# A change to a kernel

A Trainium2 kernel in Tile for eight cores. Each change is traced through the code before it is run; then its result is given, and at the end why.

## The inputs

From the reference program:

~~~python
kernel_name = 'mk_flamingo_gated_d2_seqx_r4_c59b8e'
~~~

The reference program's inputs, by name, type and shape, before any split over the cores:

~~~text
x: bfloat16 [8, 256, 256]
ctx_1024: bfloat16 [8, 77, 256]
g_xattn: bfloat16 [2]
g_ffn: bfloat16 [2]
L0_ffn_W_r: bfloat16 [256, 256]
L0_ffn_W_k: bfloat16 [256, 256]
L0_ffn_W_v: bfloat16 [256, 256]
L0_ffn_mu_r: bfloat16 [256]
L0_ffn_mu_k: bfloat16 [256]
L1_xattn_w_q: bfloat16 [256, 256]
L1_xattn_b_q: bfloat16 [256]
L1_xattn_w_kv: bfloat16 [256, 512]
L1_xattn_b_kv: bfloat16 [512]
L1_xattn_w_out: bfloat16 [256, 256]
L1_xattn_b_out: bfloat16 [256]
L1_ffn_Wg: bfloat16 [8, 256]
L1_ffn_W1: bfloat16 [8, 1024, 256]
L1_ffn_b1: bfloat16 [8, 1024]
L1_ffn_Wo: bfloat16 [256, 512]
L1_ffn_bo: bfloat16 [256]
~~~

## The kernel

This version passes the check below.

~~~python
from contextlib import ExitStack
from concourse import mybir
from concourse.kernels.custom_comms.operand import get_peer_info
from concourse.libnrt import PhysicalAddress, logical_to_physical_core_id
BF = mybir.dt.bfloat16
F32 = mybir.dt.float32
ALU = mybir.AluOpType
ACT = mybir.ActivationFunctionType
AX = mybir.AxisListType
ET = mybir.EngineType
AB = (2, 4, 6)
PAD = -3e38
KCH = 116
CH_HEADS = ((0, 2), (1, 3), (3, 2), (4, 2))
def input_shard_spec():
    s = ("core_a", "core_b", "hbm")
    return {"x": (s, None, None), "ctx_1024": (s, None, None)}
def kernel(tc, ins, outs):
    nc = tc.nc
    out = outs[0]
    V, S, P, T = nc.vector, nc.scalar, nc.gpsimd, nc.tensor
    with ExitStack() as es:
        cp = es.enter_context(tc.sbuf_pool(name="const", bufs=1))
        wp = es.enter_context(tc.sbuf_pool(name="work", bufs=2))
        pp = es.enter_context(tc.psum_pool(name="ps", bufs=1))
        def big(shape, b, dt=F32, name="big"):
            return pp.tile(shape, dt, name=f"{name}{b}", tag=f"big{b}", bufs=3)
        tp = [pp.tile([128, 8, 128], BF, name=f"tp{b}", tag=f"tp{b}", bufs=1) for b in range(2)]
        tpf = [t[:].rearrange("p a b -> p (a b)").bitcast(F32).rearrange("p (a b) -> p a b", b=128) for t in tp]
        def tpp(n, b):
            return tp[b][:, 0:n, :]
        def keep_warm(cols, n, b):
            for _ in range(n):
                T.matmul(tpf[b][:, 0 : cols // 128], ident[:],
                         ident[:].unsqueeze(1).to_broadcast([128, cols // 128, 128]), start=True, stop=True)
        def warm(t, cols):
            n = cols // 128
            T.matmul(t[:, 0:n, :], ident[:], ident[:].unsqueeze(1).to_broadcast([128, n, 128]), start=True, stop=True)
        man = ExitStack()
        man.enter_context(tc.manual_schedule(engines={ET.Pool, ET.DVE, ET.Activation, ET.PE}))
        x = cp.tile([128, 2, 256], BF, name="x")
        ctxn = cp.tile([77, 256], BF, name="ctxn")
        g4 = cp.tile([128, 4], BF, name="g4")
        vecs = cp.tile([128, 128], BF, name="vecs")
        vmu = cp.tile([6, 128], BF, name="vmu")
        rows = cp.tile([1, 512], BF, name="rows")
        wq = cp.tile([128, 2, 3, 128], BF, name="wq")
        bqr = cp.tile([3, 128], BF, name="bqr")
        wkv = cp.tile([128, 2, 512], BF, name="wkv")
        wout = cp.tile([128, 2, 256], BF, name="wout")
        boB = cp.tile([128, 256], BF, name="boB")
        WrT = cp.tile([128, 2, 256], BF, name="WrT")
        WkT = cp.tile([128, 2, 256], BF, name="WkT")
        WvT = cp.tile([128, 2, 256], BF, name="WvT")
        WoT = cp.tile([128, 4, 256], BF, name="WoT")
        W1T = [cp.tile([128, 2, 1024], BF, name=f"W1T{e}") for e in range(8)]
        every = [cp.tile([128, 7, 256], BF, name=f"every{b}") for b in range(2)]
        yo = [cp.tile([128, 256], BF, name=f"yo{b}") for b in range(2)]
        ident = cp.tile([128, 128], BF, name="ident")
        mask = cp.tile([128, 6], BF, name="mask")
        maskv = cp.tile([128, 4, 6], BF, name="maskv")
        dum = cp.tile([1, 1], F32, name="dum")
        mhalf = cp.tile([128, 1], F32, name="mhalf")
        ones = cp.tile([1, 128], BF, name="ones")
        sel3 = cp.tile([3, 3, 128], BF, name="sel3")
        xn2T = cp.tile([128, 2, 257], BF, name="xn2T")
        sts = [cp.tile([128, 9], F32, name=f"sts{b}") for b in range(2)]
        qa = [cp.tile([128, 3, 128], BF, name=f"qa{b}") for b in range(2)]
        mpad = [cp.tile([128, 3, 128], BF, name=f"mpad{b}") for b in range(2)]
        Kblk = cp.tile([128, 3, 4 * KCH], BF, name="Kblk")
        Vblk = cp.tile([KCH, 12, 3, 17], BF, name="Vblk")
        Lpad = cp.tile([128, 2, 14], F32, name="Lpad")
        V.memset(dum[:], 0.0)
        V.memset(ident[:], 1.0)
        V.memset(mask[:], 0.25)
        V.memset(maskv[:], 1.0)
        for b in range(2):
            V.memset(sts[b][:, 6:8], 0.0)
            V.memset(sts[b][:, 8:9], 256 * 1e-5)
        V.memset(mhalf[:], -0.5)
        V.memset(ones[:], 1.0)
        V.memset(xn2T[:, :, 0:1], 0.0)
        V.memset(wq[:, :, 2, 64:96], 0.0)
        V.memset(wq[:, :, :, 96:128], 0.0)
        V.memset(bqr[:], 0.0)
        xin = ins["x"][0].rearrange("(b p) d -> p b d", p=128)
        nc.sync.dma_start(out=x[:, 0, :], in_=xin[:, 0, :])
        S.dma_start(out=ctxn[:], in_=ins["ctx_1024"][0])
        nc.sync.dma_start(out=x[:, 1, :], in_=xin[:, 1, :])
        S.dma_start(out=vmu[0:2, :], in_=ins["L0_ffn_mu_r"][:].rearrange("(a b) -> a b", b=128))
        S.dma_start(out=vmu[2:4, :], in_=ins["L0_ffn_mu_k"][:].rearrange("(a b) -> a b", b=128))
        S.activation(dum[:], dum[:], ACT.Gelu)
        S.dma_start(out=wkv[:], in_=ins["L1_xattn_w_kv"][:, :].rearrange("(c p) n -> p c n", p=128))
        nc.sync.dma_start(out=vmu[4:6, :], in_=ins["L1_xattn_b_kv"][256:512].rearrange("(a b) -> a b", b=128))
        nc.sync.dma_start_transpose(out=WkT[:], in_=ins["L0_ffn_W_k"][:, :])
        nc.sync.dma_start_transpose(out=WrT[:], in_=ins["L0_ffn_W_r"][:, :])
        nc.sync.dma_start(out=rows[:, 0:256], in_=ins["L1_xattn_b_kv"][0:256].unsqueeze(0))
        nc.sync.dma_start(out=wout[:], in_=ins["L1_xattn_w_out"][:, :].rearrange("(c p) n -> p c n", p=128))
        nc.sync.dma_start(out=rows[:, 256:512], in_=ins["L1_xattn_b_out"][:].unsqueeze(0))
        nc.sync.dma_start_transpose(out=WvT[:], in_=ins["L0_ffn_W_v"][:, :])
        wqi = ins["L1_xattn_w_q"][:, :].rearrange("(c p) n -> p c n", p=128)
        for c in range(2):
            nc.sync.dma_start(out=wq[:, c, 0:2, 0:96], in_=wqi[:, c, 0:192].rearrange("p (j d) -> p j d", j=2))
        nc.sync.dma_start(out=wq[:, :, 2, 0:64], in_=wqi[:, :, 192:256])
        nc.sync.dma_start(out=bqr[0:2, 0:96], in_=ins["L1_xattn_b_q"][0:192].rearrange("(j d) -> j d", j=2))
        nc.sync.dma_start(out=bqr[2:3, 0:64], in_=ins["L1_xattn_b_q"][192:256].unsqueeze(0))
        for e in range(8):
            nc.sync.dma_start_transpose(out=W1T[e][:], in_=ins["L1_ffn_W1"][e])
        nc.sync.dma_start_transpose(out=WoT[:], in_=ins["L1_ffn_Wo"][:, :])
        P.affine_select(out=ident[:], in_=ident[:], pattern=[[-1, 128]], compare_op=ALU.is_equal,
                        fill=0.0, base=0, channel_multiplier=1)
        P.dma_start(out=g4[:, 0:2], in_=ins["g_xattn"][:].partition_broadcast(128))
        P.dma_start(out=g4[:, 2:4], in_=ins["g_ffn"][:].partition_broadcast(128))
        P.affine_select(out=mask[:], in_=mask[:], pattern=[[-16, 6]], compare_op=ALU.is_ge,
                        fill=0.0, base=0, channel_multiplier=1)
        P.affine_select(out=mask[:], in_=mask[:], pattern=[[16, 6]], compare_op=ALU.is_ge,
                        fill=0.0, base=15, channel_multiplier=-1)
        tg = cp.tile([128, 4], F32, name="tg")
        hgf0 = cp.tile([128, 1], F32, name="hgf0")
        tgx0, tgx1, tgf1 = tg[:, 0:1], tg[:, 1:2], tg[:, 3:4]
        ctxT = cp.tile([128, 2, 77], BF, name="ctxT")
        ctxR = cp.tile([128, 2, 4 * KCH], BF, name="ctxR")
        vT = cp.tile([128, 68], F32, name="vT")
        bvT = cp.tile([128, 2], BF, name="bvT")
        WgT = cp.tile([128, 16], BF, name="WgT")
        omu = cp.tile([128, 4], F32, name="omu")
        Wr1 = cp.tile([128, 2, 256], BF, name="Wr1")
        Wr2 = cp.tile([128, 2, 256], BF, name="Wr2")
        Wk1 = cp.tile([128, 2, 256], BF, name="Wk1")
        Wk2 = cp.tile([128, 2, 256], BF, name="Wk2")
        crow = cp.tile([1, 256], BF, name="crow")
        x1 = [cp.tile([128, 256], F32, name=f"x1_{b}") for b in range(2)]
        x2 = [cp.tile([128, 256], F32, name=f"x2_{b}") for b in range(2)]
        x3 = [cp.tile([128, 256], F32, name=f"x3_{b}") for b in range(2)]
        xn4T = cp.tile([128, 2, 256], BF, name="xn4T")
        comb = cp.tile([128, 2, 8], BF, name="comb")
        m8 = cp.tile([128, 2, 8], F32, name="m8")
        sn = cp.tile([128, 2, 8], F32, name="sn")
        def prep_ctx():
            pt = tp[1][:, 0:2, :]
            for c in range(2):
                T.transpose(pt[:, c, 0:77], ctxn[:, 128 * c : 128 * c + 128], ident[0:77, 0:77])
            return lambda: V.tensor_copy(ctxT[:], pt[:, :, 0:77])
        def prep_mu_t():
            T.transpose(tp[0][:, 0, 0:6], vmu[:], ident[0:6, 0:6])
        def prep_mu():
            V.tensor_copy(vT[:, 0:4], tp[0][:, 0, 0:4])
        def prep_mu2():
            V.tensor_copy(bvT[:], tp[0][:, 0, 4:6])
            V.tensor_scalar(omu[:], vT[:, 0:4], -1.0, 1.0, ALU.mult, ALU.add)
        def prep_wk():
            for c in range(2):
                S.activation(Wk2[:, c], WkT[:, c], ACT.Copy, scale=omu[:, 2 + c : 3 + c])
            P.tensor_scalar(Wk1[:, 1], WkT[:, 1], vT[:, 3:4], None, ALU.mult)
        def prep_wr():
            for c in range(2):
                V.tensor_scalar(Wr1[:, c], WrT[:, c], vT[:, c : c + 1], None, ALU.mult)
                V.tensor_scalar(Wr2[:, c], WrT[:, c], omu[:, c : c + 1], None, ALU.mult)
        def prep_tanh():
            S.activation(tg[:], g4[:], ACT.Tanh)
        def prep_sel():
            P.tensor_copy(Kblk[96:102, 0:2, 0:462].rearrange("p j (h k) -> p j h k", k=77),
                          ident[96:102, 96:102].unsqueeze(1).unsqueeze(3).to_broadcast([6, 2, 6, 77]))
            P.tensor_copy(Kblk[96:102, 2, 0:308].rearrange("p (h k) -> p h k", k=77),
                          ident[96:102, 96:100].unsqueeze(2).to_broadcast([6, 4, 77]))
        def prep_maskv():
            P.affine_select(out=maskv[:], in_=maskv[:], pattern=[[KCH, 4], [-77, 6]], compare_op=ALU.is_ge,
                            fill=0.0, base=0, channel_multiplier=1)
            P.affine_select(out=maskv[:], in_=maskv[:], pattern=[[-KCH, 4], [77, 6]], compare_op=ALU.is_ge,
                            fill=0.0, base=76, channel_multiplier=-1)
        def late_dmas():
            P.dma_start(out=vecs[0:64, :], in_=ins["L1_ffn_b1"][:, :].rearrange("e (a b) -> (e a) b", b=128))
            P.dma_start(out=vecs[64:80, :], in_=ins["L1_ffn_Wg"][:, :].rearrange("e (a b) -> (e a) b", b=128))
            P.dma_start(out=boB[:], in_=ins["L1_ffn_bo"][:].partition_broadcast(128))
        def prep_vecs():
            pt = tp[0][:, 0, :]
            T.transpose(pt[:, 0:80], vecs[0:80, :], ident[0:80, 0:80])
        def prep_vecs_copy():
            pt = tp[0][:, 0, :]
            V.tensor_copy(vT[:, 4:68], pt[:, 0:64])
            V.tensor_copy(WgT[:], pt[:, 64:80])
        def prep_pads():
            V.memset(Kblk[:, 0:2, 462:464], 0.0)
            V.memset(Kblk[:, 2, 308:464], 0.0)
            V.memset(Kblk[64:96, 2, 0:308], 0.0)
            V.memset(Lpad[:, :, 8:14], PAD)
            V.memset(ctxR[:, :, 462:464], 0.0)
        def prep_ctxr():
            P.tensor_copy(ctxR[:, :, 0:462].rearrange("p c (h k) -> p c h k", k=77),
                          ctxT[:].unsqueeze(2).to_broadcast([128, 2, 6, 77]))
        kps = []
        def prep_k(js):
            for j in js:
                n = 96 if j < 2 else 64
                kp = big([96, 77], 1)
                for c in range(2):
                    T.matmul(kp[0:n], wkv[:, c, 96 * j : 96 * j + n], ctxT[:, c, :], start=(c == 0), stop=False)
                T.matmul(kp[0:n], rows[:, 96 * j : 96 * j + n], ones[:, 0:77], start=False, stop=True)
                kps.append(kp)
        def prep_kblk():
            for j in range(3):
                n = 96 if j < 2 else 64
                kp = kps[j]
                nh = n // 16
                ks = wp.tile([96, 77], BF, name="ks", tag="ks", bufs=3)
                S.copy(ks[0:n], kp[0:n])
                P.tensor_tensor(Kblk[0:n, j, 0 : 77 * nh].rearrange("p (h k) -> p h k", k=77),
                                ks[0:n].unsqueeze(1).to_broadcast([n, nh, 77]),
                                mask[0:n, 0:nh].unsqueeze(2).to_broadcast([n, nh, 77]), ALU.mult)
        vs = [cp.tile([KCH, 288], BF, name=f"vs{cc}") for cc in range(4)]
        def prep_v(cc):
            vp = big([KCH, 256], cc % 2)
            for c in range(2):
                T.matmul(vp[:], ctxR[:, c, KCH * cc : KCH * cc + KCH], wkv[:, c, 256:512],
                         start=(c == 0), stop=(c == 1))
            return lambda: S.copy(vs[cc][:, 0:256], vp[:])
        def prep_vblk(cc):
            h0, nh = CH_HEADS[cc]
            vsj = vs[cc][:].rearrange("p (j h d) -> p j h d", j=3, d=16)
            vbj = Vblk[:].rearrange("p (j i) h d -> p j i h d", i=4)
            groups = ((0, 3, nh),) if cc < 2 else ((0, 2, nh), (2, 3, 1)) if cc == 2 else ((0, 2, nh),)
            for j0, j1, n in groups:
                mk = maskv[0:KCH, cc, h0 : h0 + n].unsqueeze(1).to_broadcast([KCH, j1 - j0, n])
                dst = vbj[:, j0:j1, cc, 0:n]
                P.tensor_tensor(dst[:, :, :, 0:16], vsj[:, j0:j1, h0 : h0 + n, :],
                                mk.unsqueeze(3).to_broadcast([KCH, j1 - j0, n, 16]), ALU.mult)
                P.tensor_copy(dst[:, :, :, 16], mk)
        def prep_cb():
            cps = big([1, 256], 0)
            for c in range(2):
                T.matmul(cps[:], bvT[:, c : c + 1], wout[:, c, :], start=(c == 0), stop=False)
            T.matmul(cps[:], ones[:, 0:1], rows[:, 256:512], start=False, stop=True)
            return lambda: S.copy(crow[:], cps[:])
        class Block:
            def __init__(self, b):
                self.b = b
            def bn(self, src, nm):
                self.src, self.nm = src, nm
                V.bn_stats(sts[self.b][:, 0:6], src)
            def ag(self):
                b, nm = self.b, self.nm
                self.mv = wp.tile([128, 2], F32, name=f"mv{nm}{b}", tag=f"mv{b}", bufs=2)
                self.rs = wp.tile([128, 1], F32, name=f"rs{nm}{b}", tag=f"rs{b}", bufs=2)
                V.bn_aggr(self.mv[:], sts[b][:])
                P.tensor_tensor(self.rs[:], self.mv[:, 1:2], mhalf[:], ALU.pow)
            def lm(self):
                b, nm = self.b, self.nm
                self.xm = wp.tile([128, 256], BF, name=f"xm{nm}{b}", tag=f"xm{b}", bufs=2)
                V.tensor_scalar(self.xm[:], self.src, self.mv[:, 0:1], None, ALU.subtract)
            def lx(self):
                b, nm = self.b, self.nm
                self.dg = wp.tile([128, 128], BF, name=f"dg{nm}{b}", tag=f"dg{b}", bufs=2)
                V.tensor_scalar(self.dg[:], ident[:], self.rs[:], None, ALU.mult)
            def lcopy(self):
                S.copy(self.dst, self.pt)
            def lt(self, dst=None, later=None):
                b = self.b
                pt = tpf[b][:, 0:2, :]
                for c in range(2):
                    T.matmul(pt[:, c, :], self.xm[:, 128 * c : 128 * c + 128], self.dg[:], start=True, stop=True)
                self.pt, self.dst = pt, dst
                if later:
                    return
                if dst is None:
                    self.xT = wp.tile([128, 2, 128], BF, name="xT", tag=f"xT{b}")
                    dst = self.xT[:]
                S.copy(dst, pt)
            def a2(self):
                b = self.b
                self.h = big([77, 128], b)
                for c in range(2):
                    T.matmul(self.h[:], ctxT[:, c, :], self.xT[:, c, :], start=(c == 0), stop=(c == 1))
                self.ge = wp.tile([77, 128], F32, name="ge", tag=f"ge{b}")
                S.activation(self.ge[:], self.h[:], ACT.Gelu)
            def a3(self):
                b = self.b
                self.g = wp.tile([77, 128], BF, name="g", tag=f"g{b}")
                V.tensor_tensor(self.g[:], self.ge[:], self.h[:], ALU.mult)
                self.y = big([128, 256], b)
                T.matmul(self.y[:], self.g[:], ctxn[:], start=True, stop=True)
            def a4(self):
                b = self.b
                V.scalar_tensor_tensor(x1[b][:], self.y[:], tgx0, x[:, b, :], ALU.mult, ALU.add)
            def b1(self):
                self.o = 1 + 128 * self.b
                self.lt(xn2T[:, :, self.o : self.o + 128])
            def b2a(self):
                b, o = self.b, self.o
                self.kr = wp.tile([128, 2, 128], BF, name="kr", tag=f"kr{b}")
                for dc in range(2):
                    kT = big([128, 128], b)
                    i = 0
                    for W, oo in ((Wk2, o - 1), (Wk1, o)):
                        for c in range(2):
                            T.matmul(kT[:], W[:, c, 128 * dc : 128 * dc + 128], xn2T[:, c, oo : oo + 128],
                                     start=(i == 0), stop=(i == 3))
                            i += 1
                    S.activation(self.kr[:, dc, :], kT[:], ACT.Relu)
                self.ka = wp.tile([128, 2, 128], BF, name="ka", tag=f"ka{b}")
                for dc in range(2):
                    S.activation(self.ka[:, dc, :], self.kr[:, dc, :], ACT.Square)
            def b2b(self):
                b, o = self.b, self.o
                r = big([128, 256], b)
                i = 0
                for c in range(2):
                    for W, oo in ((Wr1, o), (Wr2, o - 1)):
                        T.matmul(r[:], xn2T[:, c, oo : oo + 128], W[:, c, :], start=(i == 0), stop=(i == 3))
                        i += 1
                self.sr = wp.tile([128, 256], F32, name="sr", tag=f"sr{b}")
                S.activation(self.sr[:], r[:], ACT.Tanh, scale=0.5)
            def b3(self):
                b = self.b
                self.v = big([128, 256], b)
                for c in range(2):
                    T.matmul(self.v[:], self.ka[:, c, :], WvT[:, c, :], start=(c == 0), stop=(c == 1))
            def b4a(self):
                self.tmp = wp.tile([128, 256], F32, name="tmp", tag=f"tmp{self.b}")
                V.scalar_tensor_tensor(self.tmp[:], self.sr[:], 1.0, self.v[:], ALU.add, ALU.mult)
            def b4b(self):
                b = self.b
                V.scalar_tensor_tensor(x2[b][:], self.tmp[:], hgf0[:], x1[b][:], ALU.mult, ALU.add)
            def b5(self):
                b = self.b
                self.qp = [big([128, n, 128], b) for n in (1, 2)]
                for qp, js in zip(self.qp, (slice(0, 1), slice(1, 3))):
                    T.matmul(qp[:], bqr[:], sel3[:, js, :], start=True, stop=False)
            def c2(self):
                self.c2a()
                self.c2b()
            def c2a(self):
                b = self.b
                for j in range(3):
                    for c in range(2):
                        T.matmul(self.qp[j > 0][:, max(j - 1, 0), :], wq[:, c, j, :], self.xT[:, c, :], start=False,
                                 stop=(j != 1 and c == 1))
                    if j == 0:
                        S.copy(qa[b][:, 0], self.qp[0][:, 0])
                self.s = []
            def c2b(self):
                S.copy(qa[self.b][:, 1:3], self.qp[1][:])
            def c2s(self, j):
                nh = 6 if j < 2 else 4
                s = big([128, 6, 77], self.b)
                T.matmul(s[:, 0:nh, :], qa[self.b][0:96, j, :], Kblk[0:96, j, 0 : 77 * nh], start=True, stop=True)
                self.s.append((s, nh))
            def red(self, j):
                s, nh = self.s[j]
                V.tensor_reduce(mpad[self.b][:, j, 96 : 96 + nh], s[:, 0:nh, :], AX.X, ALU.max, negate=True)
            def mtr(self, j):
                mt = tpp(3, (self.b + j) % 2)
                T.transpose(mt[:, j, :], mpad[self.b][:, j, :], ident[:])
            def mcp(self, j, copy=None):
                nh = 6 if j < 2 else 4
                mt = tpp(3, (self.b + j) % 2)
                (copy or (S.copy if self.b == 0 else V.tensor_copy))(qa[self.b][96 : 96 + nh, j], mt[96 : 96 + nh, j])
            def c4(self, j, e=True):
                b = self.b
                if j == 0:
                    self.PT = wp.tile([KCH, 11, 128], BF, name="PT", tag=f"PT{b}")
                n = 4 if j < 2 else 3
                sT = big([KCH, 4, 128], b)
                for i in range(n):
                    T.matmul(sT[:, i, :], Kblk[0:102, j, KCH * i : KCH * i + KCH], qa[b][0:102, j, :],
                             start=True, stop=True)
                self.sT = sT, n
                if e:
                    self.c4e(j)
            def c4e(self, j):
                sT, n = self.sT
                S.activation(self.PT[:, 4 * j : 4 * j + n, :], sT[:, 0:n, :], ACT.Exp)
            def av(self, j):
                if j == 0:
                    self.ov = big([128, 16, 17], self.b)
                for i in range(4 if j < 2 else 3):
                    h0, n = CH_HEADS[i]
                    if j == 2:
                        n = min(n, 4 - h0)
                    parts = ((0, n),) if i == 0 else ((0, 1), (1, n)) if n > 1 else ((0, 1),)
                    for lo, hi in parts:
                        T.matmul(self.ov[:, 6 * j + h0 + lo : 6 * j + h0 + hi, :], self.PT[:, 4 * j + i, :],
                                 Vblk[:, 4 * j + i, lo:hi, :], start=(j == 0 and i == 0), stop=(j == 2 and i == 2))
            def c5rc(self):
                self.rc = wp.tile([128, 16], F32, name="rc", tag=f"rc{self.b}")
                V.reciprocal(self.rc[:], self.ov[:, :, 16])
            def c5y(self):
                self.y = big([128, 256], self.b)
                T.matmul(self.y[:], ones[:], crow[:], start=True, stop=False)
            def c5a(self, c):
                b = self.b
                if c == 0:
                    self.att = wp.tile([128, 16, 16], BF, name="att", tag=f"att{b}")
                    self.aT = wp.tile([128, 2, 128], BF, name="aT", tag=f"aT{b}")
                hs = slice(8 * c, 8 * c + 8)
                V.tensor_tensor(self.att[:, hs], self.ov[:, hs, 0:16],
                                self.rc[:, hs].unsqueeze(2).to_broadcast([128, 8, 16]), ALU.mult)
                T.transpose(tp[c][:, 0, :], self.att[:].rearrange("p h d -> p (h d)")[:, 128 * c : 128 * c + 128],
                            ident[:])
            def c5b(self, copy, c):
                copy(self.aT[:, c, :], tp[c][:, 0, :])
            def c5c(self):
                aT = self.aT
                for c in range(2):
                    T.matmul(self.y[:], aT[:, c, :], wout[:, c, :], start=False, stop=(c == 1))
            def c6(self):
                b = self.b
                V.scalar_tensor_tensor(x3[b][:], self.y[:], tgx1, x2[b][:], ALU.mult, ALU.add)
            def d2(self):
                b = self.b
                lg = tpf[b][:, 3, 0:8]
                for c in range(2):
                    T.matmul(lg, xn4T[:, c, 128 * b : 128 * b + 128],
                             WgT[:].rearrange("p (e c) -> p c e", c=2)[:, c, :], start=(c == 0), stop=(c == 1))
                self.lg = lg
            def d3(self):
                b, lg = self.b, self.lg
                V.max(m8[:, b, :], lg)
                V.tensor_copy(Lpad[:, b, 0:8], lg)
                V.memset(m8[:, b, 2:8], PAD)
                S.activation(sn[:, b, :], Lpad[:, b, 0:8], ACT.Sigmoid, bias=m8[:, b, 0:1], scale=-1.0)
        X, Y = Block(0), Block(1)
        prep_pads()
        prep_pads()
        P.tensor_copy(sel3[:], ident[0:3, 0:3].unsqueeze(2).to_broadcast([3, 3, 128]))
        X.bn(x[:, 0, :], "a"), X.ag(), X.lm()
        Y.bn(x[:, 1, :], "a")
        keep_warm(512, 5, 0)
        ctx_copy = prep_ctx()
        X.lx()
        Y.ag()
        late_dmas()
        ctx_copy()
        prep_ctxr()
        Y.lm()
        Y.lx()
        keep_warm(512, 1, 0)
        keep_warm(256, 1, 0)
        prep_tanh()
        X.lt()
        for b in range(2):
            V.memset(mpad[b][:], 0.0)
        keep_warm(256, 1, 1)
        X.a2()
        Y.lt()
        keep_warm(512, 2, 0)
        X.a3()
        Y.a2()
        S.activation(dum[:], dum[:], ACT.Exp)
        X.a4()
        prep_mu_t()
        keep_warm(512, 2, 1)
        Y.a3()
        X.bn(x1[0][:], "b")
        prep_mu()
        X.ag()
        prep_mu2()
        X.lm()
        Y.a4()
        X.lx()
        V.tensor_scalar(Wk1[:, 0], WkT[:, 0], vT[:, 2:3], None, ALU.mult)
        prep_wk()
        keep_warm(512, 1, 1)
        prep_k((0, 1))
        crow_copy = prep_cb()
        Y.bn(x1[1][:], "b")
        Y.ag()
        X.b1()
        prep_k((2,))
        prep_kblk()
        crow_copy()
        prep_wr()
        Y.lm()
        Y.lx()
        X.b2a(), X.b2b()
        Y.b1()
        prep_vecs()
        X.b3()
        V.tensor_scalar(hgf0[:], tg[:, 2:3], 0.5, None, ALU.mult)
        prep_vecs_copy()
        Y.b2a(), Y.b2b()
        X.b4a(), X.b4b()
        prep_v(0)()
        X.bn(x2[0][:], "c")
        Y.b3()
        prep_v(1)()
        X.ag()
        prep_sel()
        X.lm()
        prep_v(2)()
        Y.b4a()
        X.lx()
        X.b5()
        X.lt()
        prep_v(3)()
        Y.b5()
        Y.b4b()
        Y.bn(x2[1][:], "c"), Y.ag(), Y.lm()
        prep_maskv()
        prep_vblk(0)
        X.c2()
        X.c2s(0)
        Y.lx()
        X.c2s(1)
        Y.lt()
        X.c2s(2)
        keep_warm(256, 1, 0)
        for cc in range(1, 4):
            prep_vblk(cc)
        for b in range(2):
            P.memset(every[b][:], 0.0)
        X.red(0)
        X.mtr(0), X.mcp(0)
        Y.c2a()
        X.red(1)
        Y.c2b()
        X.mtr(1), X.mcp(1)
        X.c4(0)
        X.red(2)
        Y.c2s(0)
        X.mtr(2)
        X.mcp(2, V.tensor_copy)
        X.c4(1)
        Y.red(0)
        Y.c2s(1)
        X.c4(2)
        Y.c2s(2)
        Y.mtr(0)
        Y.red(1)
        Y.mcp(0)
        X.av(0)
        X.av(1)
        Y.mtr(1)
        X.av(2)
        Y.red(2)
        Y.c4(0)
        Y.mcp(1)
        Y.mtr(2)
        X.c5y()
        Y.c4(1)
        X.c5rc()
        Y.mcp(2)
        Y.c4(2)
        X.c5a(0)
        X.c5a(1)
        X.c5b(V.tensor_copy, 0)
        X.c5b(V.tensor_copy, 1)
        Y.av(0)
        spare = big([128, 4, 128], 0)
        warm(spare, 256)
        X.c5c()
        Y.av(1)
        S.activation(dum[:], dum[:], ACT.Sigmoid)
        Y.av(2)
        Y.c5y()
        warm(spare, 512)
        X.c6()
        Y.c5rc()
        X.bn(x3[0][:], "d")
        Y.c5a(0)
        X.ag()
        Y.c5a(1)
        X.lm()
        Y.c5b(S.copy, 0)
        Y.c5b(S.copy, 1)
        Y.c5c()
        X.lx()
        X.lt(xn4T[:, :, 0:128])
        keep_warm(512, 1, 1)
        Y.c6()
        Y.bn(x3[1][:], "d")
        Y.ag()
        Y.lm()
        top = cp.tile([128, 2, 14], F32, name="top")
        num = cp.tile([128, 2, 8], F32, name="num")
        ex = cp.tile([128, 2, 8], F32, name="ex")
        s12 = cp.tile([128, 2], F32, name="s12")
        Z = cp.tile([128, 2], F32, name="Z")
        sc = cp.tile([128, 2], F32, name="sc")
        boG = [cp.tile([128, 256], F32, name=f"boG{b}") for b in range(2)]
        rd = cp.tile([128, 2], F32, name="rd")
        def gating(b):
            c = slice(b, b + 1)
            return [
                lambda: V.match_replace(top[:, b, :], m8[:, b, :], Lpad[:, b, :], -PAD),
                lambda: V.tensor_scalar(top[:, b, 0:8], top[:, b, 0:8], -PAD, None, ALU.is_ge),
                lambda: V.reciprocal(ex[:, b], sn[:, b]),
                lambda: V.scalar_tensor_tensor(num[:, b], ex[:, b], -1.0, top[:, b, 0:8], ALU.add, ALU.mult,
                                               accum_out=s12[:, c]),
                lambda: V.tensor_scalar(ex[:, b], ex[:, b], -1.0, 0.0, ALU.add, ALU.add, accum_out=Z[:, c]),
                lambda: V.scalar_tensor_tensor(rd[:, c], Z[:, c], 1e-9, s12[:, c], ALU.mult, ALU.add),
                lambda: V.reciprocal(rd[:, c], rd[:, c]),
                lambda: V.tensor_scalar(comb[:, b], num[:, b], rd[:, c], 0.0, ALU.mult, ALU.add, accum_out=sc[:, c]),
            ]
        combB = cp.tile([128, 8, 256], BF, name="combB")
        combS = cp.tile([128, 2, 2], F32, name="combS")
        def comb_mm(q, b, bank):
            for i in range(2):
                T.matmul(tpf[bank][:, 2 * i + b, :], comb[:, b, 2 * q + i : 2 * q + i + 1].to_broadcast([128, 128]),
                         ident[:], start=True, stop=True)
        def comb_copy(q, bank, bs=(0, 1)):
            cb = tpf[bank].rearrange("p (a b) c -> p a b c", a=2)
            S.copy(combB[:, 2 * q : 2 * q + 2, :].rearrange("p a (b c) -> p a b c", b=2)[:, :, bs[0] : bs[-1] + 1, :],
                   cb[:, :, bs[0] : bs[-1] + 1, :])
        combT = cp.tile([8, 256], BF, name="combT")
        combD = [cp.tile([128, 256], BF, name=f"combD{e}") for e in range(2, 6)]
        def comb_rows():
            pt = tp[0][:, 0:2, :]
            for b in range(2):
                T.transpose(pt[0:8, b, :], comb[:, b, :], ident[:])
            S.copy(combT[:], pt[0:8].rearrange("p b c -> p (b c)"))
            for e in range(2, 6):
                nc.sync.dma_start(out=combD[e - 2][:], in_=combT[e : e + 1, :].unsqueeze(1).to_broadcast([1, 128, 256]))
        def cw(e, bs):
            return combB[:, e, bs] if e < 2 else combD[e - 2][:, bs]
        def bo_part(b):
            P.tensor_scalar(boG[b][:], boB[:], sc[:, b : b + 1], tgf1, ALU.mult, ALU.mult)
        def add_bo(b):
            P.tensor_tensor(x3[b][:], x3[b][:], boG[b][:], ALU.add)
        u = [cp.tile([128, 4, 256], BF, name=f"u{e}") for e in range(6)]
        acc = u[0]
        ys = [t.rearrange("p a b -> p (a b)")[:, 0:256] for t in tpf]
        def cbe(e, n):
            return combB[:, e, :].unsqueeze(1).to_broadcast([128, n, 256])
        def moe_tiles():
            tiles = []
            for cc in range(2):
                pb = big([128, 2, 256], cc)
                pa = big([128, 2, 256], cc)
                tiles.append((pb, pa))
            return tiles
        def moe_mm(e, tiles, ccs=(0, 1), halves=(1, 0), b=None):
            bs = slice(0, 256) if b is None else slice(128 * b, 128 * b + 128)
            for cc in ccs:
                for half in halves:
                    dst = tiles[cc][1 - half]
                    for i in range(2):
                        off = 512 * half + 128 * (2 * cc + i)
                        for c in range(2):
                            T.matmul(dst[:, i, bs], W1T[e][:, c, off : off + 128], xn4T[:, c, bs],
                                     start=(c == 0), stop=(c == 1))
        def new_sg():
            return [wp.tile([128, 2, 256], BF, name="sg", tag="sg", bufs=6) for _ in range(2)]
        def moe_act(e, tiles, sgs, ccs=(0, 1)):
            for cc in ccs:
                for i in range(2):
                    ch = 2 * cc + i
                    S.activation(sgs[cc][:, i, :], tiles[cc][0][:, i, :], ACT.Sigmoid,
                                 bias=vT[:, 4 + 8 * e + 4 + ch : 4 + 8 * e + 5 + ch])
            ab = None
            if e in AB and 1 in ccs:
                ab = wp.tile([128, 2, 256], BF, name="ab", tag="ab", bufs=3)
                for i in range(2):
                    S.activation(ab[:, i, :], tiles[1][1][:, i, :], ACT.Identity,
                                 bias=vT[:, 4 + 8 * e + 2 + i : 4 + 8 * e + 3 + i])
            return ab
        def moe_glu(e, tiles, sgs, t, ch):
            V.scalar_tensor_tensor(t[:, ch, :], tiles[ch // 2][1][:, ch % 2, :],
                                   vT[:, 4 + 8 * e + ch : 5 + 8 * e + ch], sgs[ch // 2][:, ch % 2, :],
                                   ALU.add, ALU.mult)
        def new_t():
            return wp.tile([128, 4, 256], BF, name="t", tag="t", bufs=6)
        def moe_dve(e, tiles, sgs, ab):
            t = new_t()
            for ch in range(2 if ab is not None else 4):
                moe_glu(e, tiles, sgs, t, ch)
                if e == 1 and ch == 0:
                    run(gy[5:7])
                if e == 1 and ch == 1:
                    run(gy[7:])
                    V.tensor_scalar(combS[:], comb[:, :, 6:8], tgf1, None, ALU.mult)
                if e == 7 and ch == 1:
                    add_acc(5, 1)
                    V.scalar_tensor_tensor(z[0][:], y6[0][:], combS[:, 0, 0:1], x3[0][:], ALU.mult, ALU.add)
                if e == 7 and ch == 2:
                    V.tensor_tensor(t[:, 3, :], ab3[:], sgs[1][:, 1, :], ALU.mult)
                    break
                if e in (4, 6) and ch == 1:
                    add_acc(e - 2)
            if e == 6:
                add_acc(5, 0)
            if ab is not None:
                V.tensor_tensor(t[:, 2:4, :], ab[:], sgs[1][:], ALU.mult)
            if e in (2, 4):
                weigh(e - 1, ts[e - 1], (1,), V)
            return t
        def weigh(e, t, bs_=(0, 1), eng=P):
            for b in bs_:
                bs = slice(128 * b, 128 * b + 128)
                w_ = eng.tensor_tensor(u[e][:, :, bs], t[:, :, bs],
                                     cw(e, bs).unsqueeze(1).to_broadcast([128, 4, 128]), ALU.mult)
            return w_
        def add_acc(e, b=None):
            bs = slice(0, 256) if b is None else slice(128 * b, 128 * b + 128)
            V.tensor_tensor(acc[:, :, bs], acc[:, :, bs], u[e][:, :, bs], ALU.add)
        def to_y(dst, src, b, start):
            for ch in range(4):
                T.matmul(dst, src[:, ch, 128 * b : 128 * b + 128], WoT[:, ch, :], start=(start and ch == 0),
                         stop=(ch == 3))
        z = [cp.tile([128, 256], F32, name=f"z{b}") for b in range(2)]
        ts, y6 = {}, [None, None]
        ab3 = cp.tile([128, 256], BF, name="ab3")
        sg0, ts[0] = [new_sg()[0] for _ in range(2)], new_t()
        t0 = [[big([128, 4, 128], b) for _ in range(2)] for b in range(2)]
        gx, gy = gating(0), gating(1)
        def mm0(b, half):
            for ch in range(4):
                off = 512 * half + 128 * ch
                for c in range(2):
                    T.matmul(t0[b][1 - half][:, ch, :], W1T[0][:, c, off : off + 128],
                             xn4T[:, c, 128 * b : 128 * b + 128], start=(c == 0), stop=(c == 1))
        def sig0(b, ch):
            S.activation(sg0[b][:].rearrange("p a (b c) -> p (a b) c", c=128)[:, ch, :], t0[b][0][:, ch, :],
                         ACT.Sigmoid, bias=vT[:, 8 + ch : 9 + ch])
        def glu0(b, ch):
            V.scalar_tensor_tensor(ts[0][:, ch, 128 * b : 128 * b + 128], t0[b][1][:, ch, :], vT[:, 4 + ch : 5 + ch],
                                   sg0[b][:].rearrange("p a (b c) -> p (a b) c", c=128)[:, ch, :],
                                   ALU.add, ALU.mult)
        def run(steps):
            for f in steps:
                f()
        tiles1 = moe_tiles()
        mm0(0, 1)
        X.d2()
        sig0(0, 0)
        sig0(0, 1)
        X.d3()
        Y.lx()
        mm0(0, 0)
        moe_mm(1, tiles1, (0,), (1,), b=0)
        Y.lt(xn4T[:, :, 128:256], S.copy)
        moe_mm(1, tiles1, (1,), (1,), b=0)
        sig0(0, 2)
        sig0(0, 3)
        Y.lcopy()
        run(gx[:1])
        for ch in range(4):
            glu0(0, ch)
            run(gx[1 + ch : 2 + ch])
        run(gx[5:6])
        mm0(1, 1)
        Y.d2()
        for ch in range(4):
            sig0(1, ch)
        V.max(m8[:, 1, :], Y.lg)
        run(gx[6:7])
        V.tensor_copy(Lpad[:, 1, 0:8], Y.lg)
        V.memset(m8[:, 1, 2:8], PAD)
        S.activation(sn[:, 1, :], Lpad[:, 1, 0:8], ACT.Sigmoid, bias=m8[:, 1, 0:1], scale=-1.0)
        run(gx[7:])
        run(gy[:1])
        mm0(1, 0)
        glu0(1, 0)
        run(gy[1:2])
        glu0(1, 1)
        glu0(1, 2)
        run(gy[2:3])
        glu0(1, 3)
        run(gy[3:5])
        for e in range(1, 8):
            tiles = moe_tiles() if e > 1 else tiles1
            sgs = new_sg()
            if e == 1:
                moe_mm(e, tiles, (0,), (1,), 1)
                moe_mm(e, tiles, (0,), (0,))
                comb_mm(0, 0, 0)
                comb_copy(0, 0, (0,))
                weigh(0, ts[0], (0,))
                bo_part(0)
                add_bo(0)
                moe_act(e, tiles, sgs, (0,))
                moe_mm(e, tiles, (1,), (1,), 1)
                moe_mm(e, tiles, (1,), (0,))
                ab = moe_act(e, tiles, sgs, (1,))
            elif e == 2:
                moe_mm(e, tiles, (0,))
                moe_act(e, tiles, sgs, (0,))
                moe_mm(e, tiles, (1,), (1,))
                comb_mm(0, 1, 1)
                comb_copy(0, 1, (1,))
                comb_rows()
                weigh(0, ts[0], (1,))
                moe_mm(e, tiles, (1,), (0,))
                ab = moe_act(e, tiles, sgs, (1,))
            elif e == 7:
                moe_mm(e, tiles, (0,))
                moe_mm(e, tiles, (1,), (1,))
                ab = moe_act(e, tiles, sgs)
                bo_part(1)
                add_bo(1)
                y6[:], y7 = ([big([128, 256], b) for b in range(2)] for _ in range(2))
                moe_mm(e, tiles, (1,), (0,))
                for b in range(2):
                    to_y(y6[b][:], ts[6], b, True)
                S.activation(ab3[:], tiles[1][1][:, 1, :], ACT.Identity, bias=vT[:, 63:64])
                S.activation(z[1][:], y6[1][:], ACT.Copy, scale=combS[:, 1, 0:1])
                P.tensor_tensor(z[1][:], z[1][:], x3[1][:], ALU.add)
            else:
                moe_mm(e, tiles)
                ab = moe_act(e, tiles, sgs)
            if 1 < e < 7:
                last_pool = weigh(e - 1, ts[e - 1], (0,) if e in (2, 4) else (0, 1))
            ts[e] = moe_dve(e, tiles, sgs, ab)
            if e in (3, 5):
                add_acc(e - 2)
        for b in range(2):
            if b == 0:
                to_y(ys[0], acc, 0, True)
            to_y(y7[b][:], ts[7], b, True)
        to_y(ys[1], acc, 1, True)
        V.scalar_tensor_tensor(z[0][:], ys[0], tgf1, z[0][:], ALU.mult, ALU.add)
        V.scalar_tensor_tensor(yo[0][:], y7[0][:], combS[:, 0, 1:2], z[0][:], ALU.mult, ALU.add)
        V.scalar_tensor_tensor(z[1][:], y7[1][:], combS[:, 1, 1:2], z[1][:], ALU.mult, ALU.add)
        V.scalar_tensor_tensor(yo[1][:], ys[1], tgf1, z[1][:], ALU.mult, ALU.add)
        man.close()
        tc.hold_ready_signals([list(range(8))], last_pool.ins)
        with tc.collective(replica_groups=[list(range(8))], shared_outs=[every[0][:], every[1][:]], sems=2) as cc:
            for arm in tc.SwitchCoreId([ET.Pool], n=128):
                rank = arm.logical % 8
                base = arm.logical - rank
                def phys(r):
                    return PhysicalAddress.from_phys(
                        logical_to_physical_core_id(base + r, arm.node_id_4), node_id=arm.node_id_4)
                if rank:
                    to = get_peer_info(arm.pa, phys(0))
                    for b in range(2):
                        cc.remote_dma(every[b][:, rank - 1, :], yo[b][:], remote_sem=cc.sems[b],
                                      pid=to.peer_pid, routing_id=to.peer_routing_id,
                                      dma_engine_mask=to.peer_dma_mask)
                else:
                    cc.wait_entry_barrier(synchronizes=[])
                    inc = sum(get_peer_info(phys(r), arm.pa).peer_dma_mask.bit_count() for r in range(1, 8))
                    for b in range(2):
                        cc.wait_inc(cc.sems[b], inc, acquire=[every[b][:]])
        for b in range(2):
            eng = nc.sync if b == 0 else S
            ts_ = slice(128 * b, 128 * b + 128)
            eng.dma_start(out=out[0, ts_, :], in_=yo[b][:])
            eng.dma_start(out=out[1:8, ts_, :].rearrange("r p d -> p r d"), in_=every[b][:])
~~~

## The check

Each version is built for the chip and then run in the instruction-level simulator with its race detector on. The run must end, and the outputs must be finite and agree with the reference within bounds. A version can fail by a data race, a semaphore race, a deadlock, NaN or inf, wrong values, a read of memory that it has not written, or a refusal by the build. The simulator fills memory that was never written with NaN and refuses most reads of bytes that still belong to an earlier tile. Tile gives a tile its slot at its first write; tiles of one tag take their slots in the order in which the code first writes them, while other ready work may be reordered; a deadlock over slots is found when the kernel is built.

## Change 1, to the kernel above

~~~diff
--- before.py
+++ after.py
@@ -8,7 +8,7 @@
 ACT = mybir.ActivationFunctionType
 AX = mybir.AxisListType
 ET = mybir.EngineType
-AB = (2, 4, 6)
+AB = (4, 6)
 PAD = -3e38
 KCH = 116
 CH_HEADS = ((0, 2), (1, 3), (3, 2), (4, 2))
@@ -417,6 +417,8 @@
                 V.max(m8[:, b, :], lg)
                 V.tensor_copy(Lpad[:, b, 0:8], lg)
                 V.memset(m8[:, b, 2:8], PAD)
+            def d3s(self):
+                b = self.b
                 S.activation(sn[:, b, :], Lpad[:, b, 0:8], ACT.Sigmoid, bias=m8[:, b, 0:1], scale=-1.0)
         X, Y = Block(0), Block(1)
         prep_pads()
@@ -535,7 +537,6 @@
         Y.c4(0)
         Y.mcp(1)
         Y.mtr(2)
-        X.c5y()
         Y.c4(1)
         X.c5rc()
         Y.mcp(2)
@@ -544,32 +545,33 @@
         X.c5a(1)
         X.c5b(V.tensor_copy, 0)
         X.c5b(V.tensor_copy, 1)
+        X.c5y()
         Y.av(0)
-        spare = big([128, 4, 128], 0)
-        warm(spare, 256)
         X.c5c()
         Y.av(1)
         S.activation(dum[:], dum[:], ACT.Sigmoid)
         Y.av(2)
         Y.c5y()
+        spare = big([128, 4, 128], 0)
         warm(spare, 512)
+        Y.c5rc()
         X.c6()
-        Y.c5rc()
+        Y.c5a(0)
+        Y.c5a(1)
         X.bn(x3[0][:], "d")
-        Y.c5a(0)
         X.ag()
-        Y.c5a(1)
         X.lm()
         Y.c5b(S.copy, 0)
         Y.c5b(S.copy, 1)
         Y.c5c()
+        Y.c6()
         X.lx()
         X.lt(xn4T[:, :, 0:128])
         keep_warm(512, 1, 1)
-        Y.c6()
         Y.bn(x3[1][:], "d")
         Y.ag()
         Y.lm()
+        Y.lx()
         top = cp.tile([128, 2, 14], F32, name="top")
         num = cp.tile([128, 2, 8], F32, name="num")
         ex = cp.tile([128, 2, 8], F32, name="ex")
@@ -604,9 +606,10 @@
         combT = cp.tile([8, 256], BF, name="combT")
         combD = [cp.tile([128, 256], BF, name=f"combD{e}") for e in range(2, 6)]
         def comb_rows():
-            pt = tp[0][:, 0:2, :]
+            pt = tpf[0][:, 0:2, :]
             for b in range(2):
-                T.transpose(pt[0:8, b, :], comb[:, b, :], ident[:])
+                T.matmul(pt[:, b, :], comb[:, b, :].unsqueeze(1).to_broadcast([128, 16, 8]), ident[:],
+                         start=True, stop=True)
             S.copy(combT[:], pt[0:8].rearrange("p b c -> p (b c)"))
             for e in range(2, 6):
                 nc.sync.dma_start(out=combD[e - 2][:], in_=combT[e : e + 1, :].unsqueeze(1).to_broadcast([1, 128, 256]))
@@ -702,8 +705,8 @@
         sg0, ts[0] = [new_sg()[0] for _ in range(2)], new_t()
         t0 = [[big([128, 4, 128], b) for _ in range(2)] for b in range(2)]
         gx, gy = gating(0), gating(1)
-        def mm0(b, half):
-            for ch in range(4):
+        def mm0(b, half, chs=range(4)):
+            for ch in chs:
                 off = 512 * half + 128 * ch
                 for c in range(2):
                     T.matmul(t0[b][1 - half][:, ch, :], W1T[0][:, c, off : off + 128],
@@ -721,17 +724,17 @@
         tiles1 = moe_tiles()
         mm0(0, 1)
         X.d2()
+        X.d3()
+        mm0(0, 0, (0, 1))
+        Y.lt(xn4T[:, :, 128:256], True)
+        mm0(0, 0, (2, 3))
+        moe_mm(1, tiles1, halves=(1,), b=0)
         sig0(0, 0)
+        Y.lcopy()
         sig0(0, 1)
-        X.d3()
-        Y.lx()
-        mm0(0, 0)
-        moe_mm(1, tiles1, (0,), (1,), b=0)
-        Y.lt(xn4T[:, :, 128:256], S.copy)
-        moe_mm(1, tiles1, (1,), (1,), b=0)
+        X.d3s()
         sig0(0, 2)
         sig0(0, 3)
-        Y.lcopy()
         run(gx[:1])
         for ch in range(4):
             glu0(0, ch)
@@ -745,7 +748,7 @@
         run(gx[6:7])
         V.tensor_copy(Lpad[:, 1, 0:8], Y.lg)
         V.memset(m8[:, 1, 2:8], PAD)
-        S.activation(sn[:, 1, :], Lpad[:, 1, 0:8], ACT.Sigmoid, bias=m8[:, 1, 0:1], scale=-1.0)
+        Y.d3s()
         run(gx[7:])
         run(gy[:1])
         mm0(1, 0)
~~~

### Trace

1. The hunks, in order.
 - `AB` loses 2: expert 2's value half is no longer biased on ScalarE into tag `ab`; the `big1` tile is read by VectorE.
 - `d3` is split; its Sigmoid into `sn` becomes `d3s`.
 - `X.c5y()` moves below `X.c5b`, changing the place of a `big0` write on the PE.
 - `spare` (`big0`) moves below `Y.c5y()`; `warm(spare, 256)` goes. `Y.c5rc`, `Y.c5a`, `Y.c6` and `Y.lx` move earlier.
 - `comb_rows` replaces two transposes into `tp[0]` by two matmuls into `tpf[0][:, 0:2, :]`, with a three-dimensional broadcast `lhsT`.
 - `mm0` gains `chs`; the start of the expert phase is reordered (`t0`, `tiles1`, `tpf[1]`, `xn4T`).
 - The written-out Sigmoid for Y becomes `Y.d3s()`.

2. `AB = (4, 6)`. For e=2 `moe_act` returns `ab = None`, so `moe_dve` runs ch 0..3. Channel 2 reads `tiles[1][1][:, 0, :]` with bias `vT` column 4+16+2 = 22; the removed path used 4+8e+2+i = 22 and 23. Gates `sgs[1][:, 0..1, :]` are written by the second `moe_act` call of e=2. All four channels of `t` are written before `weigh(2, ...)`. The `weigh(1, ..., (1,), V)` test uses `e in (2, 4)`, not `AB`, so it stays. The arithmetic is the same.

3. Does the later release of that `big1` tile close a cycle? Each tag has three slots and each expert takes two. With e2 pb=A, pa=B, e3 can take C and A, and e4's pb may then need B. B is freed by e2's glu on VectorE, which stands before all of e3's and e4's VectorE work and waits only on e2's matmuls and sigmoids. None of those waits on e4. No cycle.

4. `X.c5y` and `spare`. The first writes in `big0` run `s0 A, s1 B, s2 C, sT0 A, sT1 B, sT2 C, ov A, y B, spare C`. The order y before spare is unchanged. Y opens with `start=True, stop=False` and is completed in `X.c5c`. Could a `start=True` between them clear its bits? Only `Y.av(0)` lies between, in a `big1` bank; the Trainium skill's PSUM page confines the clearing to the output's own bank. The sum survives.

5. `spare` is now written only by `warm(spare, 512)`, n=4, and nobody reads it. Then `t0[0][0]`, `t0[0][1]` and `tiles1[0]` pb take the three slots between them, which are free once `X.c5a` has read `ov`, `X.c6` has read `y` and the warm matmul has finished. These VectorE reads stand before the expert phase and do not wait on it.

6. The reordered Y chain. VectorE: `Y.c5rc`, `X.c6`, both `Y.c5a`, X's statistics and `X.lm`, `Y.c6`, `X.lx`, Y's statistics, `Y.lm`, `Y.lx`. `Y.c5rc` needs `Y.av(2)`; `Y.c6` needs `Y.c5c` on PE, which needs the two `Y.c5b` copies on ScalarE. PE reaches `Y.c5c` before `X.lt`; ScalarE reaches `Y.c5b` before X's `lt` copy. Nothing before `Y.c6` needs `X.lx`, so no wait points backwards.

7. Is `tp` overwritten too early? `Y.c5a(0)` transposes into `tp[0]` after `X.c5b(.., 0)` has been written in the code, and `X.lt` and `keep_warm(512, 1, 1)` follow `Y.c5b`. These are tracked tile accesses, so Tile orders the reuse. `Y.lx` reads `rs` from `Y.ag` and writes a fresh two-slot `dg1`; its reader `Y.lt` comes later. This closes.

8. Expert phase, PE: `mm0(0,1)`, `X.d2`, `mm0(0,0,(0,1))`, `Y.lt`, `mm0(0,0,(2,3))`, e=1 gates for b=0. The two `mm0` calls cover ch 0..3 once each; every channel's two-matmul group is finished before the next starts in that bank. `Y.lt(..., True)` returns after setting `pt` and `dst`, and `Y.lcopy` uses them. The matmuls before `lcopy` use `bs = 0:128` of `xn4T`, already copied by `X.lt`. `mm0(1,1)` reads 128:256 after `lcopy`.

9. `big1` order: `tiles1[1]` pb is first written by the e=1 gates, then `t0[1][0]`, then `t0[1][1]`, taking the slots of Y's last `sT`, `ov` and `y`. `Y.c6` is now earlier still. `big0`'s next tile, `tiles1[0]` pa, waits for `t0[0][0]`, read by four `sig0` calls that do not depend on anything later than `Y.lt` and `X.d3`. No deadlock.

10. Does any `sn` read precede its write? `X.d3s()` stands before `run(gx[:1])`, and `reciprocal(ex, sn)` is gx[2]. For Y, `V.max`, copy and memset are still written out, `Y.d3s()` follows with b=1, and gy[2] follows that. `Y.d3` is not called. The memset touches columns 2:8, not the bias column 0. Closed.

11. `comb_rows`. `comb[:, b, :]` is [128, 8] BF; `unsqueeze(1)` and the broadcast give [128, 16, 8], 128 stationary columns, column m holding gate m mod 8. With `ident` moving, out[m, n] = comb[n, m mod 8], so partitions 0:8 hold the wanted transpose. The output is [128, 128] fp32 in one bank; 2×128 columns are contiguous, so `"p b c -> p (b c)"` merges to 256 and matches `combT` [8, 256]. One nonzero product per sum keeps the bf16 value exact.

12. Is that operand legal? Dim 0 steps partitions and the later dims, [0,16] and [1,8], are element steps, as the SBUF page asks of any operand; K=128 and M=128 fit. `comb_mm` already feeds a zero-step stationary operand, and moving ones have three dims. A builder restriction of plain stationary operands to two dims is not shown; the Trainium skill does not state one. Bank `tp0` was last used by `comb_mm(0, 0, 0)`, whose `comb_copy` is earlier in the code, and Tile orders it.

13. Forecast: no certain fault was met. The riskiest new access is the `lhsT` `comb[:, b, :].unsqueeze(1).to_broadcast([128, 16, 8])`; its sizes agree with the 128-partition output and `pt[0:8]` reads exactly one copy of the eight gates. A pass is expected, with a build refusal as the main residual risk.

Verdict before the run: it passes the check (chance of passing: 88 in 100).

### Result

The version was refused by the build.

~~~text
AssertionError: matmul: the stationary operand (lhsT) lowers to [[16, 128], [0, 16], [1, 8]], which must be a [K, M] pattern with exactly one free dimension (got 3 dims including the partition dim); slice or rearrange lhsT so its free dims merge (the compiler back end: "RHS AP can only have one free dimension")
~~~

## Trying a fix

The message rejects the stationary operand of a matmul: [[16, 128], [0, 16], [1, 8]] has 128 partitions at row step 16, then 16 zero-step copies, then eight gates. That is `comb[:, b, :].unsqueeze(1).to_broadcast([128, 16, 8])` in `comb_rows`, introduced by this change. A step 0, count 16 dimension cannot merge with the step 1, count 8 dimension, so two free dimensions remain where exactly one is allowed. Step 12 took general operand legality as sufficient and missed this rule. `comb_mm` has only one free dimension, so its broadcast is unaffected. The repair must supply one free dimension in gate order. Since `combT` reads only `pt[0:8]`, the 16 copies are unnecessary: `comb[:, b, :]` gives K=128, M=8 directly. Narrowing the output to `pt[0:8, b, :]` matches it, keeps the new fp32 matmul, and needs no replicated gate tile. The other printed stationary operands have one free dimension.

~~~diff
--- before.py
+++ after.py
@@ -609,6 +609,5 @@
             pt = tpf[0][:, 0:2, :]
             for b in range(2):
-                T.matmul(pt[:, b, :], comb[:, b, :].unsqueeze(1).to_broadcast([128, 16, 8]), ident[:],
-                         start=True, stop=True)
+                T.matmul(pt[0:8, b, :], comb[:, b, :], ident[:], start=True, stop=True)
             S.copy(combT[:], pt[0:8].rearrange("p b c -> p (b c)"))
             for e in range(2, 6):
~~~

The stationary operand becomes [128, 8], the moving identity is [128, 128], and the output is [8, 128] in fp32. Both matmuls fill exactly the `pt[0:8]` region copied to `combT`; the second start leaves the first one's data intact. No tile or slot is added. The residual risk is an ordering or slot fault in the moved expert-phase calls that the build refusal hid, but their write orders recount cleanly. Chance of passing: 90 in 100.

The patched version passed the check.

The pass confirms that `comb[:, b, :]` with output `pt[0:8, b, :]` is accepted and that no second fault fails the check; it was not run on a chip. The patch cures the fault and gives up only the replicated columns, whose results nothing read. Step 12 did not wholly miss the rule: it raised "A builder restriction of plain stationary operands to two dims" and set it aside. The other hunks passed together, none tested alone.

## Why change 1 failed

The deciding rule comes from the build's message: a stationary operand must be a [K, M] pattern whose free dimensions merge into one. Two neighbouring ones, each of more than one element, merge only if the outer step equals the inner step times the inner count, here 1 × 8 = 8; a broadcast's step is 0. Before the change `T.transpose(pt[0:8, b, :], comb[:, b, :], ident[:])` took the gates as a plain slice, without that inserted dimension.

On a chip. The build refuses this version, so no program exists and nothing reaches a chip.

The trace in hindsight. Step 12 went wrong. It derived the later dimensions "[0,16] and [1,8]" correctly, then passed them because `comb_mm` "already feeds a zero-step stationary operand, and moving ones have three dims". Neither matches. In `comb_mm` the broadcast starts from a single column and leaves one free dimension, [0, 128]; the moving operand is a different operand, and the rule in the message is about `lhsT`.

The passing code gave the contrast: its stationary operands, such as `self.xm[:, 128 * c : 128 * c + 128]`, `W1T[e][:, c, off : off + 128]` and `qa[self.b][0:96, j, :]`, all reduce to one free dimension, while `rhs` and outputs may carry more. The SBUF page's rule that the step cites tells which dimension selects partitions, which is another question than how many free dimensions `lhsT` may have.

Step 11's arithmetic concerns the values and the output's layout, not the form of `lhsT`. Step 2's "The arithmetic is the same" is true only up to rounding, because the removed path rounded the biased value half to bf16 in `ab` before the product; the refusal does not turn on this. Step 13 named the right operand and the right residual risk, yet forecast a pass.

To carry over. When a change gives `T.matmul` a new `lhsT`, write out its [step, count] pairs and check that the free dimensions merge into one; a broadcast inserted in front of a dimension of several elements has step 0 and does not merge, even though the same shape is accepted as `rhs`.
